# A change to a kernel

A Trainium2 kernel in Tile for eight cores. Each change is traced through the code before it is run; then its result is given, and at the end why.

## The inputs

From the reference program:

~~~python
kernel_name = 'mk_macaron_d2_jaxref_r8_45e3f5'
~~~

The reference program's inputs, by name, type and shape, before any split over the cores:

~~~text
L0_attn_x: bfloat16 [1, 1024, 256]
L0_attn_Wq: bfloat16 [256, 256]
L0_attn_bq: bfloat16 [256]
L0_attn_Wk: bfloat16 [256, 256]
L0_attn_bk: bfloat16 [256]
L0_attn_Wv: bfloat16 [256, 256]
L0_attn_bv: bfloat16 [256]
L0_attn_Wo: bfloat16 [256, 256]
L0_attn_bo: bfloat16 [256]
L0_ffn_gate_w: bfloat16 [2, 256]
L0_ffn_w_gate: bfloat16 [2, 1024, 256]
L0_ffn_w_up: bfloat16 [2, 1024, 256]
L0_ffn_w_down: bfloat16 [2, 256, 1024]
L1_attn_in_proj_w: bfloat16 [1344, 256]
L1_attn_conv_w: bfloat16 [768, 1, 4]
L1_attn_conv_b: bfloat16 [768]
L1_attn_dt_bias: bfloat16 [64]
L1_attn_A_log: bfloat16 [64]
L1_attn_D: bfloat16 [64]
L1_attn_norm_w: bfloat16 [512]
L1_attn_out_proj_w: bfloat16 [256, 512]
L1_ffn_rw1: bfloat16 [256, 128]
L1_ffn_rw2: bfloat16 [128, 8]
L1_ffn_w1: bfloat16 [8, 256, 1024]
L1_ffn_b1: bfloat16 [8, 1024]
L1_ffn_w2: bfloat16 [8, 1024, 256]
L1_ffn_b2: bfloat16 [8, 256]
~~~

## The kernel

This version passes the check below. Parts that the changes do not touch are left out, as marked.

~~~python
from concourse import mybir
import concourse.bass as bass
A = mybir.ActivationFunctionType
AL = mybir.AluOpType
AX = mybir.AxisListType
bf = mybir.dt.bfloat16
f32 = mybir.dt.float32
hf = mybir.dt.float16
u32 = mybir.dt.uint32
PSUM = bass.MemoryType.PSUM
RG = [list(range(8))]
NEG = -1.0e30
STOP = 6
def input_shard_spec():
    ax = ("core_a", "core_b", "hbm")
    s = {"L0_attn_x": (None, ax, None)}
    for n in ("Wq", "Wk", "Wv"):
        s["L0_attn_" + n] = (ax, None)
    for n in ("bq", "bk", "bv"):
        s["L0_attn_" + n] = (ax,)
    return s
class Kern:
    def __init__(self, tc, ins, outs):
        self.tc, self.nc, self.ins, self.outs = tc, tc.nc, ins, outs
    def dep(self, i, on):
        self.tc.add_manual_dep(i.ins, on.ins.name, mybir.DependencyInfo(mybir.DependencyClass.Sync, mybir.DependencyReason.DATA), reason="pace")
    def setup(self, cp):
        nc, ins = self.nc, self.ins
        self.cp = cp
        S, Q, G = nc.sync, nc.scalar, nc.gpsimd
        xb = cp.tile([128, 256], bf, name="xb")
        S.dma_start(out=xb[:], in_=ins["L0_attn_x"][0])
        self.gwn = cp.tile([2, 256], bf, name="gwn")
        Q.dma_start(out=self.gwn[:], in_=ins["L0_ffn_gate_w"][:, :])
        self.WgT = cp.tile([128, 2, 2, 1024], bf, name="WgT")
        self.WuT = cp.tile([128, 2, 2, 1024], bf, name="WuT")
        self.WdT = cp.tile([128, 2, 8, 256], bf, name="WdT")
# ... lines 38 to 40 left out
        self.WoT = cp.tile([128, 2, 256], bf, name="WoT")
        S.dma_start_transpose(out=self.WoT[:], in_=ins["L0_attn_Wo"][:, :])
        self.WinT = cp.tile([128, 2, 1344], bf, name="WinT")
        self.WpT = cp.tile([128, 4, 256], bf, name="WpT")
        self.qkvn = cp.tile([96, 256], bf, name="qkvn")
        for i, n in enumerate(("Wq", "Wk", "Wv")):
            Q.dma_start(out=self.qkvn[32 * i:32 * i + 32, :], in_=ins["L0_attn_" + n][:, :])
        self.b1n = cp.tile([64, 128], bf, name="b1n")
        Q.dma_start(out=self.b1n[:], in_=ins["L1_ffn_b1"].rearrange("e (i f) -> (e i) f", f=128))
        self.bqkv = cp.tile([128, 3, 32], bf, name="bqkv")
        for i, n in enumerate(("bq", "bk", "bv")):
            Q.dma_start(out=self.bqkv[:, i, :], in_=ins["L0_attn_" + n][:].partition_broadcast(128))
        self.bob = cp.tile([128, 256], bf, name="bob")
        Q.dma_start(out=self.bob[:], in_=ins["L0_attn_bo"][:].partition_broadcast(128))
        self.rw1 = cp.tile([128, 2, 128], bf, name="rw1")
        Q.dma_start(out=self.rw1[:], in_=ins["L1_ffn_rw1"].rearrange("(k p) h -> p k h", p=128))
        self.rw2 = cp.tile([128, 8], bf, name="rw2")
        Q.dma_start(out=self.rw2[:], in_=ins["L1_ffn_rw2"][:, :])
        self.bC = cp.tile([40, 256], bf, name="bC")
        self.x = cp.tile([128, 256], f32, name="x0")
        self.idb = cp.tile([128, 128], bf, name="idb")
# ... lines 62 to 64 left out
        self.idh = cp.tile([128, 128], hf, name="idh")
        self.nhalf = cp.tile([128, 1], f32, name="nhalf")
        self.wz = cp.tile([128, 512], bf, name="wz")
# ... lines 68 to 72 left out
        self.dum = cp.tile([128, 2], f32, name="dum")
        nc.vector.memset(self.dum[:], 0.0)
    def table(self, f):
        self.nc.scalar.activation(self.dum[:, 1:2], self.dum[:, 0:1], f)
    def warm(self, p, n):
        for i in range(n):
            self.nc.tensor.matmul(p, lhsT=self.wz[:, 0:128], rhs=self.wz[:, 0:p.shape[-1]], start=True, stop=True)
    def loads1(self, sp):
        nc, ins, cp, S = self.nc, self.ins, self.cp, self.nc.sync
        L = []
        self.Wn = sp.tile([128, 11, 256], bf, name="Wn", bufs=1)
        wi = ins["L1_attn_in_proj_w"]
        L.append(S.dma_start(out=self.Wn[:, 0:10, :], in_=wi[0:1280, :].rearrange("(r p) d -> p r d", p=128)))
        L.append(S.dma_start(out=self.Wn[0:64, 10, :], in_=wi[1280:1344, :]))
        self.Wpn = sp.tile([128, 2, 512], bf, name="Wpn", bufs=1)
        L.append(S.dma_start(out=self.Wpn[:], in_=ins["L1_attn_out_proj_w"].rearrange("(r p) d -> p r d", p=128)))
        self.w2o = cp.tile([128, 8, 256], bf, name="w2o")
        pid = S.partition_id()
        L.append(S.dma_start(out=self.w2o[:], in_=ins["L1_ffn_w2"][bass.ds(pid, 1)].rearrange("e (k p) i -> p (e k) i", p=128)))
        self.b2o = cp.tile([1, 256], bf, name="b2o")
        L.append(S.dma_start(out=self.b2o[:], in_=ins["L1_ffn_b2"][bass.ds(pid, 1), :]))
        L.append(S.dma_start(out=self.bC[0:8, :], in_=ins["L1_ffn_b2"][:, :]))
        cw = ins["L1_attn_conv_w"].rearrange("c o k -> (c o k)")
        cb = ins["L1_attn_conv_b"]
        self.cwb = cp.tile([128, 768, 4], bf, name="cwb")
        L.append(S.dma_start(out=self.cwb[:].rearrange("p c k -> p (c k)"), in_=cw.partition_broadcast(128)))
        self.cbBC = cp.tile([128, 2], bf, name="cbBC")
        L.append(S.dma_start(out=self.cbBC[:], in_=cb[512:768].rearrange("(t p) -> p t", p=128)))
        L.append(S.dma_start(out=self.cbx[0:1, :], in_=cb[0:512].unsqueeze(0)))
        self.hv = cp.tile([128, 3, 64], bf, name="hv")
        for i, n in enumerate(("dt_bias", "A_log", "D")):
            L.append(S.dma_start(out=self.hv[:, i, :], in_=ins["L1_attn_" + n][:].partition_broadcast(128)))
        self.nw = cp.tile([128, 4], bf, name="nw")
        L.append(S.dma_start(out=self.nw[:], in_=ins["L1_attn_norm_w"].rearrange("(c p) -> p c", p=128)))
        self.dep(L[0], self.after_gather)
        self.w1 = cp.tile([128, 8, 2, 1024], bf, name="w1")
        self.w2 = cp.tile([128, 8, 8, 256], bf, name="w2")
        self.loads = L
    def loads2(self, e0, e1, after=None):
        ins, S = self.ins, self.nc.sync
        L = self.loads
        for e in range(e0, e1):
            for d, s, pat in ((self.w1, "L1_ffn_w1", "(k p) i -> p k i"), (self.w2, "L1_ffn_w2", "(k p) i -> p k i")):
                i = S.dma_start(out=d[:, e], in_=ins[s][e].rearrange(pat, p=128))
                self.dep(i, L[-2])
                if after is not None:
                    self.dep(i, after)
                    after = None
                L.append(i)
    def prep_router0(self):
        nc, tc, cp = self.nc, self.tc, self.cp
        with tc.tile_pool(name="pp", bufs=1, space=PSUM) as pp:
            self.gwT = cp.tile([128, 2, 2], bf, name="gwT")
            p = pp.tile([128, 2, 2], bf, name="pg")
            for k in range(2):
                nc.tensor.transpose(p[:, k, :], self.gwn[:, k * 128:(k + 1) * 128], self.idb[:2, :2])
            nc.vector.tensor_copy(self.gwT[:], p[:])
    def prep_attn(self, pp):
        nc, tc, cp = self.nc, self.tc, self.cp
        self.cm = cp.tile([128, 128], bf, name="cm")
# ... lines 133 to 135 left out
        self.WqkT = cp.tile([128, 2, 128], bf, name="WqkT")
        self.WvT = cp.tile([128, 2, 32], bf, name="WvT")
        nc.gpsimd.memset(self.WqkT[:], 0.0)
        p = pp.tile([128, 4, 128], f32, name="pg", bufs=2)[:].rearrange("p a b -> p (a b)").bitcast(bf)[:, 0:192].rearrange("p (k f) -> p k f", k=2)
# ... lines 140 to 144 left out
        oh = cp.tile([128, 32], f32, name="ohb")
# ... lines 146 to 152 left out
        self.bqk = cp.tile([128, 1], f32, name="bqk")
# ... lines 154 to 157 left out
    def prep_ffn1(self, pp):
        nc, tc, cp = self.nc, self.tc, self.cp
        self.iota8 = cp.tile([128, 8], f32, name="iota8")
        nc.gpsimd.iota(self.iota8[:], pattern=[[1, 8]], base=0, channel_multiplier=0, allow_small_or_imprecise_dtypes=True)
        self.onesm = cp.tile([128, 128], bf, name="onesm")
        nc.gpsimd.memset(self.onesm[:], 1.0)
        self.b1c = cp.tile([128, 64], f32, name="b1c")
        if True:
            p = pp.tile([128, 4, 128], f32, name="pu", bufs=2)[:].rearrange("p a b -> p (a b)").bitcast(bf)[:, 0:64]
            nc.tensor.transpose(p, self.b1n[:], self.idb[:64, :64])
            nc.vector.tensor_copy(self.b1c[:], p)
        b1o = cp.tile([128, 8], f32, name="b1o")
        nc.vector.tensor_copy(b1o[:], self.b1c[:, bass.ds(self.pv * 8, 8)])
        self.Go = cp.tile([128, 8], hf, name="Go")
        nc.scalar.activation(self.Go[:], b1o[:], A.Gelu)
    def consts_mamba(self):
        nc, tc, cp = self.nc, self.tc, self.cp
        G = nc.gpsimd
        self.cbx = cp.tile([128, 512], bf, name="cbx")
        G.memset(self.cbx[:], 0.0)
        self.one0 = cp.tile([128, 128], bf, name="one0")
        G.memset(self.one0[:], 0.0)
        G.memset(self.one0[0:1, :], 1.0)
        def tri(nm, up):
            t = cp.tile([128, 128], bf, name=nm)
            G.memset(t[:], 1.0)
            if up:
                G.affine_select(out=t[:], in_=t[:], compare_op=AL.is_ge, fill=0.0, base=0, pattern=[[1, 128]], channel_multiplier=-1)
            else:
                G.affine_select(out=t[:], in_=t[:], compare_op=AL.is_gt, fill=0.0, base=0, pattern=[[-1, 128]], channel_multiplier=1)
            return t
# ... lines 189 to 199 left out
        o = cp.tile([128, 128], bf, name="Uones")
        G.memset(o[:], 1.0)
        self.U.append(o)
        self.m1 = cp.tile([128, 128], bf, name="m1")
        self.m2 = cp.tile([128, 128], bf, name="m2")
# ... lines 205 to 209 left out
    def consts_mamba2(self):
        nc, tc, cp = self.nc, self.tc, self.cp
        G = nc.gpsimd
        self.idr = cp.tile([128, 16, 32], bf, name="idr")
        for b in range(4):
            s = slice(32 * b, 32 * b + 32)
            G.tensor_copy(self.idr[s], self.idb[s, s].unsqueeze(1).to_broadcast([32, 16, 32]))
        self.blk = cp.tile([128, 128], bf, name="blk")
        G.memset(self.blk[:], 0.0)
        self.idz = cp.tile([128, 32, 16], bf, name="idz")
        G.tensor_copy(self.idz[:], self.idr[:].rearrange("p h l -> p l h"))
        G.memset(self.idz[:, 0:1, :], 0.0)
        for b in range(4):
            G.memset(self.blk[32 * b:32 * b + 32, 32 * b:32 * b + 32], 1.0)
        self.later = cp.tile([128, 1], f32, name="later")
        pg = G.partition_id()
        lt8 = cp.tile([128, 8], f32, name="lt8")
        G.memset(lt8[:], 1.0)
        G.memset(lt8[:, 0:1], 0.0)
        G.tensor_copy(self.later[:], lt8[:, bass.ds(pg, 1)])
        self.hall = cp.tile([128, 9, 2, 3], hf, name="hall")
        G.memset(self.hall[:, 0], 0.0)
    def prep_mamba1(self):
        nc, tc, cp = self.nc, self.tc, self.cp
        G = nc.gpsimd
        self.cbf = cp.tile([128, 2], f32, name="cbf")
        G.tensor_copy(self.cbf[:], self.cbBC[:])
        self.hvf = cp.tile([128, 3, 64], f32, name="hvf")
        G.tensor_copy(self.hvf[:], self.hv[:])
        self.nwf = cp.tile([128, 4], f32, name="nwf")
        G.tensor_copy(self.nwf[:], self.nw[:])
    def prep_mamba1b(self):
        nc = self.nc
        G = nc.gpsimd
        nc.scalar.activation(self.hvf[:, 1, :], self.hvf[:, 1, :], A.Exp)
        G.tensor_scalar(self.hvf[:, 1, :], self.hvf[:, 1, :], -1.0, None, op0=AL.mult)
    def turn_mamba(self, bank):
        nc = self.nc
        for k in range(2):
            for r0, r1 in ((0, 4), (4, 8), (8, 11)):
                p = bank()[:].bitcast(bf)
                for r in range(r0, r1):
                    q = 128 if r < 10 else 64
                    nc.tensor.transpose(p[:, (r - r0) * 128:(r - r0) * 128 + q], self.Wn[0:q, r, k * 128:k * 128 + 128], self.idb[:q, :q])
                c0, c1 = r0 * 128, min(r1 * 128, 1344)
                (nc.scalar.copy if k else nc.vector.tensor_copy)(self.WinT[:, k, c0:c1], p[:, 0:c1 - c0])
        for c in range(0, 4, 2):
            p = bank()[:].bitcast(bf)
            for d in range(2):
                for r in range(2):
                    nc.tensor.transpose(p[:, d * 256 + r * 128:d * 256 + r * 128 + 128], self.Wpn[:, r, (c + d) * 128:(c + d) * 128 + 128], self.idb[:])
            for d in range(2):
                nc.vector.tensor_scalar(self.WpT[:, c + d, :], p[:, d * 256:d * 256 + 256], self.nwf[:, c + d:c + d + 1], None, op0=AL.mult)
    def own_ce(self, p):
        nc = self.nc
        self.ce = self.cp.tile([1, 256], bf, name="ce")
        c = p[0:1, 0:256]
        for it in range(8):
            nc.tensor.matmul(c, lhsT=self.Go[:, it:it + 1], rhs=self.w2o[:, it, :], start=(it == 0), stop=(it == 7))
        self.cef = self.cp.tile([1, 256], f32, name="cef")
        nc.scalar.copy(self.cef[:], c)
    def prep_mamba2(self):
        nc, cp = self.nc, self.cp
        self.Wc = cp.tile([128, 4, 2, 768], bf, name="Wc")
        for k in range(4):
            nc.gpsimd.tensor_tensor(self.Wc[:, k], self.WinT[:, :, 512:1280], self.cwb[:, :, k].unsqueeze(1).to_broadcast([128, 2, 768]), op=AL.mult)
    def ln(self, x, sp, pp, p=None):
        nc = self.nc
        st = sp.tile([128, 6], f32, name="st")
        mv = sp.tile([128, 2], f32, name="mv")
        nc.vector.bn_stats(st[:], x[:])
        nc.vector.bn_aggr(mv[:], st[:])
        ve = sp.tile([128, 1], f32, name="ve")
        nc.vector.tensor_scalar(ve[:], mv[:, 1:2], 1e-5, None, op0=AL.add)
        rs = sp.tile([128, 1], f32, name="rs")
        nc.gpsimd.tensor_tensor(rs[:], ve[:], self.nhalf[:], op=AL.pow)
        xnT = sp.tile([128, 2, 128], hf, name="xnT")
        xn = sp.tile([128, 256], hf, name="xnb")
        nc.vector.tensor_scalar(xn[:], x[:], mv[:, 0:1], rs[:, 0:1], op0=AL.subtract, op1=AL.mult)
        if p is None:
            p = pp.tile([128, 2, 128], hf, name="pTb")[:]
        for k in range(2):
            nc.tensor.transpose(p[:, k, :], xn[:, k * 128:(k + 1) * 128], self.idh[:])
        nc.vector.tensor_copy(xnT[:], p[:])
        return xnT
    def ffn0(self, x, xo, tag, early=None, last=None, fill=0, keep=0):
        nc, tc = self.nc, self.tc
        with tc.tile_pool(name="f0s" + tag, bufs=2) as sp, tc.tile_pool(name="f0p" + tag, bufs=1, space=PSUM) as pp:
            if fill:
                self.warm(pp.tile([128, 4, 128], f32, name="pg", bufs=2)[:].rearrange("p a b -> p (a b)"), fill)
            xnT = self.ln(x, sp, pp)
            lg = pp.tile([128, 2], f32, name="lg")
            for k in range(2):
                nc.tensor.matmul(lg[:], lhsT=xnT[:, k, :], rhs=self.gwT[:, k, :], start=(k == 0), stop=(k == 1))
            if early:
                early(pp)
            lgs = sp.tile([128, 2], f32, name="lgs")
            d = sp.tile([128, 4], f32, name="d")
            th = sp.tile([128, 1], f32, name="th")
            co = sp.tile([128, 2], f32, name="co")
            def router1():
                nc.vector.tensor_copy(lgs[:], lg[:])
                nc.vector.tensor_tensor(d[:, 0:1], lgs[:, 0:1], lgs[:, 1:2], op=AL.subtract)
                nc.vector.scalar_tensor_tensor(d[:, 1:2], d[:, 0:1], -1.0, d[:, 0:1], op0=AL.mult, op1=AL.max)
                nc.vector.tensor_scalar(co[:, 0:1], d[:, 0:1], 0.0, None, op0=AL.is_ge)
            def router2():
                nc.scalar.activation(th[:], d[:, 1:2], A.Tanh, scale=0.5)
            def router3():
                nc.vector.tensor_scalar(d[:, 2:3], th[:], 0.25, 0.25, op0=AL.mult, op1=AL.add)
                nc.vector.tensor_tensor(co[:, 0:1], co[:, 0:1], d[:, 2:3], op=AL.mult)
                nc.vector.tensor_tensor(co[:, 1:2], d[:, 2:3], co[:, 0:1], op=AL.subtract)
            ys = [pp.tile([128, 256], f32, name="y%d" % e) for e in range(2)]
            t = sp.tile([128, 256], f32, name="t")
            prev = None
            def down(e, g, h):
                for j in range(4):
                    nc.tensor.matmul(ys[e][:], lhsT=h[:, j, :], rhs=self.WdT[:, e, g * 4 + j, :], start=(g == 0 and j == 0), stop=(g == 1 and j == 3))
                if e == 0 and g == 1:
                    nc.vector.scalar_tensor_tensor(t[:], ys[0][:], co[:, 0:1], x[:], op0=AL.mult, op1=AL.add)
            router1()
            for e in range(2):
                for g in range(2):
                    pg = pp.tile([128, 4, 128], f32, name="pg", bufs=2)
                    pu = pp.tile([128, 4, 128], f32, name="pu", bufs=2)
                    for W, p in ((self.WgT, pg), (self.WuT, pu)):
                        for j in range(4):
                            f0 = (g * 4 + j) * 128
                            for k in range(2):
                                nc.tensor.matmul(p[:, j, :], lhsT=W[:, e, k, f0:f0 + 128], rhs=xnT[:, k, :], start=(k == 0), stop=(k == 1))
                    sg = sp.tile([128, 4, 128], hf, name="sg")
                    nc.scalar.activation(sg[:], pg[:], A.Silu)
                    h = sp.tile([128, 4, 128], hf, name="h", bufs=3)
                    nc.vector.tensor_tensor(h[:], pu[:], sg[:], op=AL.mult)
                    if keep and e == 0:
                        self.warm(ys[1][:], keep)
                    if prev is None:
                        router2()
                        router3()
                    else:
                        down(*prev)
                    prev = (e, g, h)
            if last:
                last()
            down(*prev)
            nc.vector.scalar_tensor_tensor(xo[:], ys[1][:], co[:, 1:2], t[:], op0=AL.mult, op1=AL.add)
    def open_cc(self, dst):
        cm = self.tc.collective(replica_groups=RG, shared_outs=[dst], sems=1)
        return cm, cm.__enter__(), dst
    def send_cc(self, h, src, **kw):
        cm, cc, dst = h
        (r,) = cc.sems
        inc = cc.remote_dma_broadcast_einops(dst, src, remote_sem=r, **kw)
        cc.wait_inc(r, inc, acquire=[dst])
        cm.__exit__(None, None, None)
    def a2a(self, dst, src):
        self.send_cc(self.open_cc(dst[:]), src[:], rearrange="R p S f -> S p R f")
    def open_attn(self):
        self.xall = self.cp.tile([128, 8, 2, 128], hf, name="xall")
        self.xall_cc = self.open_cc(self.xall[:])
    def attn(self, x, xo):
        nc, tc, cp = self.nc, self.tc, self.cp
        xall = self.xall
        with tc.tile_pool(name="ats", bufs=2) as sp:
            xbo = sp.tile([128, 256], f32, name="xbo", bufs=1)
            ctxs = sp.tile([128, 8, 32], hf, name="ctxs", bufs=1)
            ctxr = sp.tile([128, 8, 32], hf, name="ctxr", bufs=1)
            with tc.tile_pool(name="atp", bufs=1, space=PSUM) as pp:
                bank = lambda: pp.tile([128, 512], f32, name="S", bufs=4)
                xnT = self.ln(x, sp, pp, bank()[:].bitcast(hf)[:, 0:256].rearrange("p (k f) -> p k f", k=2))
                self.send_cc(self.xall_cc, xnT[:], repeat="R p k f -> S p R k f")
                self.warm(bank()[:], 8)
                nc.gpsimd.tensor_tensor(xbo[:], x[:], self.bob[:], op=AL.add)
                QT = sp.tile([64, 1024], hf, name="QT", bufs=1)
                KT = sp.tile([64, 1024], hf, name="KT", bufs=1)
                qa = sp.tile([128, 8, 64], hf, name="qa", bufs=1)
                va = sp.tile([128, 8, 2, 17], hf, name="va", bufs=1)
                nc.gpsimd.memset(va[:, :, :, 16:17], 1.0)
                nc.gpsimd.memset(qa[:], 0.0)
                for half in range(2):
                    sl = slice(half * 512, half * 512 + 512)
                    p = bank()
                    for k in range(2):
                        i0 = nc.tensor.matmul(p[:], lhsT=self.WqkT[:, k, :], rhs=xall[:, half * 4:half * 4 + 4, k, :], start=(k == 0), stop=(k == 1))
                        if half == 0 and k == 0:
                            self.after_gather = i0
                    nc.scalar.activation(QT[:, sl], p[0:64, :], A.Identity, bias=self.bqk[0:64, 0:1])
                    nc.vector.tensor_scalar(KT[:, sl], p[64:128, :], self.bqk[64:128, 0:1], None, op0=AL.add)
                p = bank()
                for i in range(8):
                    for k in range(2):
                        nc.tensor.matmul(p[:, 32 * i:32 * i + 32], lhsT=xall[:, i, k, :], rhs=self.WvT[:, k, :], start=(k == 0), stop=(k == 1))
                bv = self.bqkv[:, 2, :].unsqueeze(1).to_broadcast([128, 8, 32]).rearrange("p i (h f) -> p i h f", h=2)
                nc.vector.tensor_tensor(va[:, :, :, 0:16], p[:, 0:256].rearrange("p (i h f) -> p i h f", i=8, h=2), bv, op=AL.add)
                self.loads1(sp)
                self.loads2(0, 4)
                cx = pp.tile([128, 512], f32, name="cx")
                ctx = cx[:, 0:272].rearrange("p (i h f) -> p i h f", i=8, h=2)
                pq = cx[0:64, 272:400]
                mx = sp.tile([128, 8, 2, 2], f32, name="mx", bufs=1)
                def scores(i, c0, w, last):
                    Sh = [bank() for h in range(2)]
                    n = c0 + w
                    wf = w
                    if last:
                        wf = w - 128
                        for h in range(2):
# ... lines 416 to 432 left out
                def queries(i):
                    nc.tensor.matmul(pq, lhsT=self.idh[0:64, 0:64], rhs=QT[:, i * 128:i * 128 + 128], start=True, stop=False)
                    nc.tensor.matmul(pq, lhsT=qa[:, i, :], rhs=self.idh[:], start=False, stop=True)
                    QAs[i] = sp.tile([64, 128], hf, name="QA", bufs=3)
                    nc.scalar.copy(QAs[i][:], pq)
                def probs(i, c0, w, last, tail):
                    STs = [bank() if tail else pp.tile([128, 512], f32, name="ST", bufs=3) for h in range(2)]
# ... lines 440 to 444 left out
                    for h in range(2):
                        P = sp.tile([128, 512], hf, name="P", bufs=12)
# ... lines 447 to 451 left out
                def values(i):
                    for h in range(2):
                        for kt in range(i + 1):
                            nc.tensor.matmul(ctx[:, i, h, :], lhsT=Ps[i, h, kt // 4 * 512][:, (kt % 4) * 128:(kt % 4) * 128 + 128], rhs=va[:, kt, h, :],
                                             start=(kt == 0), stop=(kt == i))
                def finish(i0, i1):
                    rc = sp.tile([128, 4, 2, 1], f32, name="rc")
                    nc.vector.reciprocal(rc[:], ctx[:, i0:i1, :, 16:17])
                    nc.vector.tensor_tensor(ctxs[:, i0:i1, :].rearrange("p i (h f) -> p i h f", h=2), ctx[:, i0:i1, :, 0:16], rc[:].to_broadcast([128, 4, 2, 16]), op=AL.mult)
# ... lines 461 to 465 left out
                N = len(units)
                for k in range(N + 6):
                    if k < N:
                        scores(*units[k])
                    if 1 <= k <= N and units[k - 1][3]:
                        queries(units[k - 1][0])
                    if 0 <= k - 3 < N:
# ... lines 473 to 475 left out
                    if k == N + 2:
                        self.ctx_cc = self.open_cc(ctxr[:])
                    if 0 <= k - 6 < N and units[k - 6][3]:
                        values(units[k - 6][0])
                        if units[k - 6][0] == 4:
                            finish(4, 8)
                finish(0, 4)
                self.send_cc(self.ctx_cc, ctxs[:], rearrange="R p S f -> S p R f")
                self.turn_mamba(bank)
                self.warm(bank()[:], 2)
            self.prep_mamba1b()
            self.table(A.Silu)
            with tc.tile_pool(name="at3", bufs=1, space=PSUM) as pp:
                p = pp.tile([128, 2, 128], hf, name="pc")
# ... lines 490 to 493 left out
                cT = sp.tile([128, 2, 128], hf, name="cT")
                nc.vector.tensor_copy(cT[:], p[:])
                o = pp.tile([128, 256], f32, name="o")
                for k in range(2):
                    nc.tensor.matmul(o[:], lhsT=cT[:, k, :], rhs=self.WoT[:, k, :], start=(k == 0), stop=(k == 1))
                nc.vector.tensor_tensor(xo[:], o[:], xbo[:], op=AL.add)
                self.own_ce(pp.tile([128, 512], f32, name="c"))
    def gather_ce(self):
        nc, tc, cp = self.nc, self.tc, self.cp
        ca = cp.tile([1, 8, 256], bf, name="cea")
        nc.gpsimd.tensor_tensor(self.ce[:], self.cef[:], self.b2o[:], op=AL.add)
        with tc.collective(replica_groups=RG, shared_outs=[ca[:]], sems=1) as cc:
            (r,) = cc.sems
            inc = cc.remote_dma_broadcast_einops(ca[:], self.ce[:], remote_sem=r, repeat="R p f -> S p R f")
            cc.wait_inc(r, inc, acquire=[ca[:]])
        nc.sync.dma_start(out=self.bC[32:40, :], in_=ca[:])
    def ffn1(self, x, xo, tag, mid=None, last=None, fill=0):
        nc, tc = self.nc, self.tc
        with tc.tile_pool(name="f1s" + tag, bufs=2) as sp, tc.tile_pool(name="f1p" + tag, bufs=1, space=PSUM) as pp:
            if fill:
                self.warm(pp.tile([128, 4, 128], f32, name="ph", bufs=3)[:].rearrange("p a b -> p (a b)"), fill)
            xnT = self.ln(x, sp, pp)
            hp = pp.tile([128, 128], f32, name="rt")
            for k in range(2):
                nc.tensor.matmul(hp[:], lhsT=self.rw1[:, k, :], rhs=xnT[:, k, :], start=(k == 0), stop=(k == 1))
            hid = sp.tile([128, 128], hf, name="hid")
            nc.scalar.activation(hid[:], hp[:], A.Gelu)
            def up(u):
                e, g = u // 2, u % 2
                ph = pp.tile([128, 4, 128], f32, name="ph", bufs=3)
                for j in range(4):
                    i0 = (g * 4 + j) * 128
                    for k in range(2):
                        nc.tensor.matmul(ph[:, j, :], lhsT=self.w1[:, e, k, i0:i0 + 128], rhs=xnT[:, k, :], start=(k == 0), stop=(k == 1))
                hb = sp.tile([128, 4, 128], hf, name="hb", bufs=3)
                nc.vector.tensor_tensor(hb[:], ph[:], self.b1c[:, u * 4:u * 4 + 4].unsqueeze(2).to_broadcast([128, 4, 128]), op=AL.add)
                h = sp.tile([128, 4, 128], hf, name="h", bufs=4)
                nc.scalar.activation(h[:], hb[:], A.Gelu)
                return e, g, h
            lg = sp.tile([128, 8], f32, name="lg")
            mx = sp.tile([128, 8], f32, name="mx")
            ix = sp.tile([128, 8], u32, name="ix")
            ixf = sp.tile([128, 8], f32, name="ixf")
            oh = sp.tile([128, 2, 8], bf, name="oh")
            dl = sp.tile([128, 8], f32, name="dl")
            th = sp.tile([128, 8], f32, name="th8")
            dn = sp.tile([128, 8], f32, name="dn")
            ex = sp.tile([128, 8], f32, name="ex")
            sm = sp.tile([128, 1], f32, name="sm")
            rsm = sp.tile([128, 1], f32, name="rsm")
            wg = sp.tile([128, 2], f32, name="wg")
            c = sp.tile([128, 8], f32, name="c")
            c1 = sp.tile([128, 8], f32, name="c1")
            V = nc.vector
            def route1():
                lp = pp.tile([128, 8], f32, name="rt")
                nc.tensor.matmul(lp[:], lhsT=hid[:], rhs=self.rw2[:], start=True, stop=True)
                V.tensor_copy(lg[:], lp[:])
                V.max_with_indices(mx[:], ix[:], lg[:])
                V.tensor_scalar(dl[:], mx[:], mx[:, 0:1], None, op0=AL.subtract)
                nc.scalar.activation(th[:], dl[:], A.Tanh, scale=0.5)
                V.tensor_copy(ixf[:], ix[:])
            def route2():
                for k in range(2):
                    V.tensor_scalar(oh[:, k, :], self.iota8[:], ixf[:, k:k + 1], None, op0=AL.is_equal)
                V.tensor_scalar(dn[:], th[:], -1.0, 1.0, op0=AL.mult, op1=AL.add)
                V.reciprocal(dn[:], dn[:])
                V.scalar_tensor_tensor(ex[:], th[:], 1.0, dn[:], op0=AL.add, op1=AL.mult)
                V.tensor_reduce(sm[:], ex[:], axis=AX.X, op=AL.add)
            def route3():
                V.reciprocal(rsm[:], sm[:])
                V.tensor_scalar(wg[:], ex[:, 0:2], rsm[:, 0:1], 0.5, op0=AL.mult, op1=AL.mult)
                V.tensor_scalar(c1[:], oh[:, 0, :], wg[:, 0:1], None, op0=AL.mult)
                V.scalar_tensor_tensor(c[:], oh[:, 1, :], wg[:, 1:2], c1[:], op0=AL.mult, op1=AL.add)
            pre = [up(0)]
            route1()
# ... lines 570 to 573 left out
            cm = sp.tile([128, 40], bf, name="cmx")
            nc.gpsimd.memset(cm[:], 0.0)
            nc.gpsimd.tensor_copy(cm[:, 0:8], c[:])
            if mid:
                mid()
            accs = [x]
            ye = {}
            ca = sp.tile([128, 8, 16], bf, name="ca", bufs=1)
            def counts():
                cnt = pp.tile([128, 16], f32, name="rt")
                nc.tensor.matmul(cnt[:], lhsT=self.onesm[:], rhs=oh[:].rearrange("p k e -> p (k e)"), start=True, stop=True)
                cs = sp.tile([128, 16], bf, name="cs")
                nc.vector.tensor_scalar(cs[:], cnt[:], 1.0, None, op0=AL.min)
                with tc.collective(replica_groups=RG, shared_outs=[ca[:]], sems=1) as cc:
                    (r,) = cc.sems
                    inc = cc.remote_dma_broadcast_einops(ca[:], cs[:], remote_sem=r, repeat="R p f -> S p R f")
                    cc.wait_inc(r, inc, acquire=[ca[:]])
            def down(e, g, h):
                if g == 0:
                    ye[e] = pp.tile([128, 256], f32, name="y", bufs=2)
                for j in range(4):
                    nc.tensor.matmul(ye[e][:], lhsT=h[:, j, :], rhs=self.w2[:, e, g * 4 + j, :], start=(g == 0 and j == 0), stop=(g == 1 and j == 3))
                if g == 1:
                    na = xo if e == 7 else sp.tile([128, 256], f32, name="acc")
                    nc.vector.scalar_tensor_tensor(na[:], ye.pop(e)[:], c[:, e:e + 1], accs[-1][:], op0=AL.mult, op1=AL.add)
                    accs.append(na)
            def others():
                act = sp.tile([128, 16], f32, name="act")
                nc.vector.tensor_reduce(act[:], ca[:].rearrange("p r f -> p f r"), axis=AX.X, op=AL.max)
                t1 = sp.tile([128, 8], f32, name="t1")
                t2 = sp.tile([128, 8], f32, name="t2")
                nc.vector.tensor_scalar(t1[:], act[:, 0:8], wg[:, 0:1], None, op0=AL.mult)
                nc.vector.scalar_tensor_tensor(t2[:], act[:, 8:16], wg[:, 1:2], t1[:], op0=AL.mult, op1=AL.add)
                nc.vector.tensor_tensor(cm[:, 32:40], t2[:], c[:], op=AL.subtract)
            def others2():
                pm = pp.tile([40, 128], bf, name="rt")
                nc.tensor.transpose(pm[:], cm[:], self.idb[:])
                cmT = sp.tile([40, 128], bf, name="cmT")
                nc.vector.tensor_copy(cmT[:], pm[:])
                return cmT
            def others3(cmT):
                yb = pp.tile([128, 256], f32, name="rt")
                nc.tensor.matmul(yb[:], lhsT=cmT[:], rhs=self.bC[:], start=True, stop=True)
                na = sp.tile([128, 256], f32, name="acc")
                nc.vector.tensor_tensor(na[:], yb[:], accs[-1][:], op=AL.add)
                accs.append(na)
            queue = list(pre)
            for u in range(2, 16):
# ... lines 622 to 631 left out
                if u == 15:
                    others3(cmT)
            if last:
                last()
            down(*queue[14])
            down(*queue[15])
    def open_halo(self):
        self.hall_cc = self.open_cc(self.hall[:, 1:9])
    def mamba(self, x, xo):
        nc, tc, cp = self.nc, self.tc, self.cp
        V, G, T, AC = nc.vector, nc.gpsimd, nc.tensor, nc.scalar
        pv = self.pv
        q8 = lambda t: t.rearrange("p (h f) -> p h f", f=8)
        hb = lambda t: t.unsqueeze(2).to_broadcast([128, 64, 8])
        with tc.tile_pool(name="mas", bufs=1) as sp, tc.tile_pool(name="map", bufs=1, space=PSUM) as pp:
            bank = lambda nm, bufs=1: pp.tile([128, 512], f32, name=nm, bufs=bufs)
            xp = sp.tile([128, 2, 131], hf, name="xp")
            self.warm(bank("y")[:], 10)
            xnT = self.ln(x, sp, pp, bank("A")[:].bitcast(hf)[:, 0:256].rearrange("p (k f) -> p k f", k=2))
            hs = sp.tile([128, 2, 3], hf, name="hs")
            V.tensor_copy(hs[:], xnT[:, :, 125:128])
            self.send_cc(self.hall_cc, hs[:], repeat="R p k f -> S p R k f")
            Sr = sp.tile([128, 8, 80], bf, name="Sr")
            Sr_cc = self.open_cc(Sr[:])
            G.tensor_copy(xp[:, :, 3:131], xnT[:])
            pd = bank("A")
            for k in range(2):
                T.matmul(pd[:, 128:192], lhsT=xnT[:, k, :], rhs=self.WinT[:, k, 1280:1344], start=(k == 0), stop=(k == 1))
            gd = bank("gd")
            for k in range(2):
                T.matmul(gd[:], lhsT=xnT[:, k, :], rhs=self.WinT[:, k, 0:512], start=(k == 0), stop=(k == 1))
            px = bank("px")
            T.matmul(px[:], lhsT=self.one0[:], rhs=self.cbx[:], start=True, stop=False)
            for k in range(2):
                T.matmul(px[:], lhsT=xp[:, k, 3:131], rhs=self.Wc[:, 3, k, 0:512], start=False, stop=False)
            zt = sp.tile([128, 64], f32, name="zt")
            z = sp.tile([128, 64], f32, name="z")
            V.tensor_tensor(zt[:], pd[:, 128:192], self.hvf[:, 0, :], op=AL.add)
            V.tensor_scalar(z[:], zt[:], 60.0, None, op0=AL.min)
            AC.activation(z[:], z[:], A.Exp)
            AC.activation(z[:], z[:], A.Ln, bias=1.0)
            dt = sp.tile([128, 64], f32, name="dt")
            V.tensor_tensor(dt[:], z[:], zt[:], op=AL.max)
            V.tensor_scalar(dt[:], dt[:], 100.0, 0.0, op0=AL.min, op1=AL.max)
            Adt = sp.tile([128, 64], f32, name="Adt")
            Ah = sp.tile([128, 2, 64], bf, name="Ah")
# ... lines 678 to 680 left out
            at = sp.tile([128, 64], f32, name="at")
            th = sp.tile([128, 2, 64], bf, name="th")
            AC.activation(at[:], Adt[:], A.Exp)
            V.tensor_copy(th[:, 0], at[:])
            V.tensor_tensor(th[:, 1], at[:], th[:, 0], op=AL.subtract)
            dc = bank("dc")
            for i in range(7):
                for j in range(2):
                    T.matmul(dc[:, i * 64:i * 64 + 64], lhsT=self.U[i][:], rhs=Ah[:, j, :], start=(j == 0), stop=(j == 1))
            de = sp.tile([128, 7, 64], f32, name="de")
            AC.activation(de[:], dc[:, 0:448].rearrange("p (i h) -> p i h", i=7), A.Exp)
            self.table(A.Silu)
            V.tensor_copy(xp[:, :, 0:3], self.hall[:, bass.ds(pv, 1)].rearrange("p o k f -> p (o k) f"))
            LT = sp.tile([128, 64, 32], bf, name="LT")
            R = sp.tile([128, 4, 2, 32, 16], bf, name="R")
            for g in (3, 0, 1, 2):
                for j in range(2):
                    (G if g == 3 else V).tensor_tensor(R[:, g, j], self.idz[:], th[:, j, 16 * g:16 * g + 16].unsqueeze(1).to_broadcast([128, 32, 16]), op=AL.mult)
            BC = sp.tile([128, 2, 128], bf, name="BC")
            pbc = bank("pbc")
            for t in range(2):
                p = pbc[:, 128 * t:128 * t + 128]
                for kk in range(4):
                    for k in range(2):
                        T.matmul(p, lhsT=self.Wc[:, kk, k, 512 + 128 * t:640 + 128 * t], rhs=xp[:, k, kk:kk + 128],
                                 start=(kk == 0 and k == 0), stop=(kk == 3 and k == 1))
            for t in range(2):
                AC.activation(BC[:, t, :], pbc[:, 128 * t:128 * t + 128], A.Silu, bias=self.cbf[:, t:t + 1])
            dtd = sp.tile([128, 64], f32, name="dtd")
            G.tensor_tensor(dtd[:], dt[:], de[:, 5, :], op=AL.mult)
            Sx = sp.tile([128, 8, 80], bf, name="Sx")
            G.tensor_scalar(Sx[:].bitcast(f32)[:, :, 32:40], de[:, 6, :].rearrange("p (s h) -> p s h", s=8), self.later[:, 0:1], None, op0=AL.mult)
            pas = {}
            def spread(g):
                pas[g] = bank("pa", 2)
                for j in range(2):
                    T.matmul(pas[g][:], lhsT=self.blk[:], rhs=R[:, g, j].rearrange("p l h -> p h l"), start=(j == 0), stop=(j == 1))
            def lscan(g):
                L = LT[:, 16 * g:16 * g + 16, :]
                V.tensor_tensor_scan(L.rearrange("p h l -> p (h l)"), pas[g][:], self.idr[:].rearrange("p h l -> p (h l)"), 0.0, op0=AL.mult, op1=AL.add)
            spread(0)
            for kk in range(3):
                for k in range(2):
                    T.matmul(px[:], lhsT=xp[:, k, kk:kk + 128], rhs=self.Wc[:, kk, k, 0:512], start=False, stop=(kk == 2 and k == 1))
            xt = sp.tile([128, 512], bf, name="xt")
# ... lines 726 to 732 left out
            Bt = sp.tile([128, 128], bf, name="Bt")
            V.tensor_copy(Bt[:], pb)
            xw = sp.tile([128, 3, 512], bf, name="xw")
            V.tensor_tensor(q8(xw[:, 2]), q8(xt[:]), hb(dtd[:]), op=AL.mult)
            GT = sp.tile([128, 128], bf, name="GT")
            GD = sp.tile([128, 32], bf, name="GD")
# ... lines 739 to 744 left out
            xdt = sp.tile([128, 512], bf, name="xdt")
            G.tensor_tensor(q8(xdt[:]), q8(xt[:]), hb(dt[:]), op=AL.mult)
            self.send_cc(Sr_cc, Sx[:], rearrange="R p S f -> S p R f")
            Hx = sp.tile([128, 8, 64], bf, name="Hx")
            G.memset(Hx[:, 0, :], 0.0)
            Hr = sp.tile([128, 8, 64], bf, name="Hr")
            Hr_cc = self.open_cc(Hr[:])
            AC.copy(GT[:], pg[:, 0:128])
            sg = sp.tile([128, 512], bf, name="sg")
# ... lines 754 to 756 left out
            G12 = sp.tile([128, 2, 128], bf, name="G12")
# ... lines 758 to 761 left out
            def mask(g):
                MTs[g] = sp.tile([128, 16, 32], bf, name="MT", bufs=4)
                V.tensor_tensor(MTs[g][:], LT[:, 16 * g:16 * g + 16, :], GD[:].unsqueeze(1).to_broadcast([128, 16, 32]), op=AL.mult)
            def diag(g):
                for h in range(16):
                    hh = g * 16 + h
                    for b in range(4):
                        s = slice(32 * b, 32 * b + 32)
                        T.matmul(y[g // 2][s, hh % 32 * 8:hh % 32 * 8 + 8], lhsT=MTs[g][s, h, :], rhs=xdt[s, hh * 8:hh * 8 + 8], start=True, stop=True)
            mask(0)
# ... lines 772 to 777 left out
            d0 = sp.tile([128, 8, 8, 8], f32, name="d0")
            Sc = sp.tile([128, 64, 8], bf, name="Sc")
            Hs = sp.tile([128, 64, 8], f32, name="Hs")
            flat = lambda t: t.rearrange("n q c -> n (q c)")
            for i in range(2):
                h4, q32 = slice(4 * i, 4 * i + 4), slice(32 * i, 32 * i + 32)
                AC.copy(Sc[:, q32].rearrange("n q c -> n c q"), Sr[:, :, q32])
                V.tensor_copy(d0[:, h4], Sr[:].bitcast(f32)[:, :, 32 + 4 * i:36 + 4 * i].rearrange("n c h -> n h c").unsqueeze(2).to_broadcast([128, 4, 8, 8]))
            for i in range(2):
                h4, q32 = slice(4 * i, 4 * i + 4), slice(32 * i, 32 * i + 32)
                V.tensor_tensor_scan(flat(Hs[:, q32]), d0[:, h4].rearrange("n h f c -> n (h f c)"), flat(Sc[:, q32]), 0.0, op0=AL.mult, op1=AL.add)
                AC.copy(Hx[:, 1:8, q32], Hs[:, q32].rearrange("n q c -> n c q")[:, 0:7])
            self.send_cc(Hr_cc, Hx[:], rearrange="R p S f -> S p R f")
            Eg = sp.tile([128, 3, 512], bf, name="Eg")
            xD = sp.tile([128, 512], bf, name="xD")
            G.tensor_tensor(q8(xD[:]), q8(xt[:]), hb(self.hvf[:, 2, :]), op=AL.mult)
            for i in range(2):
                G.tensor_tensor(q8(Eg[:, i]), q8(sg[:]), hb(de[:, 2 * i, :]), op=AL.mult)
            off = []
            for i, tag in enumerate(("A", "dc")):
                p = bank(tag)
                T.matmul(p[:], lhsT=G12[:, i], rhs=xw[:, i], start=True, stop=True)
                t = sp.tile([128, 512], bf, name="po%d" % i)
# ... lines 801 to 806 left out
            mask(3)
            po = bank("px")
            T.matmul(po[:], lhsT=BC[:, 1, :], rhs=Hr[:].rearrange("n r q -> n (r q)"), start=True, stop=True)
            diag(3)
            pos = sp.tile([128, 512], bf, name="pos")
            AC.copy(pos[:], po[:])
            ys = sp.tile([128, 512], bf, name="ys")
            for i in range(2):
                AC.copy(ys[:, 256 * i:256 * i + 256], y[i][:, 0:256])
            V.tensor_tensor(xD[:], xD[:], sg[:], op=AL.mult)
            V.tensor_tensor(q8(Eg[:, 2]), q8(sg[:]), hb(de[:, 4, :]), op=AL.mult)
            t = [sp.tile([128, 512], bf, name="t%d" % i) for i in range(4)]
            V.tensor_tensor(t[0][:], off[0][:], Eg[:, 0], op=AL.mult)
            V.tensor_tensor(t[2][:], pos[:], Eg[:, 2], op=AL.mult)
            V.tensor_tensor(t[1][:], off[1][:], Eg[:, 1], op=AL.mult)
            V.tensor_tensor(t[0][:], t[0][:], xD[:], op=AL.add)
            V.tensor_tensor(t[3][:], ys[:], sg[:], op=AL.mult)
            V.tensor_tensor(t[1][:], t[1][:], t[2][:], op=AL.add)
            V.tensor_tensor(t[3][:], t[3][:], t[0][:], op=AL.add)
            yv = sp.tile([128, 512], bf, name="yv")
            V.tensor_tensor(yv[:], t[1][:], t[3][:], op=AL.add)
            ss = sp.tile([128, 1], f32, name="ss")
            AC.activation(t[2][:], yv[:], A.Square, accum_out=ss[:])
            self.table(A.Gelu)
            p = bank("A")[:].bitcast(bf)[:, 0:512].rearrange("p (k f) -> p k f", k=4)
            for k in range(4):
                T.transpose(p[:, k, :], yv[:, k * 128:k * 128 + 128], self.idb[:])
            yT = sp.tile([128, 4, 128], bf, name="yT")
            V.tensor_copy(yT[:], p)
            V.tensor_scalar(ss[:], ss[:], 1.0 / 512.0, 1e-5, op0=AL.mult, op1=AL.add)
            rs = sp.tile([128, 1], f32, name="rs2")
            G.tensor_tensor(rs[:], ss[:], self.nhalf[:], op=AL.pow)
            o = bank("gd")[:, 0:256]
            for k in range(4):
                T.matmul(o, lhsT=yT[:, k, :], rhs=self.WpT[:, k, :], start=(k == 0), stop=(k == 3))
            V.scalar_tensor_tensor(xo[:], o, rs[:, 0:1], x[:], op0=AL.mult, op1=AL.add)
    def output(self, x):
        nc, tc, cp = self.nc, self.tc, self.cp
        xb = cp.tile([128, 256], bf, name="xob")
        nc.vector.tensor_copy(xb[:], x[:])
        xa = cp.tile([128, 8, 256], bf, name="xoa")
        with tc.collective(replica_groups=RG, shared_outs=[xa[:]], sems=1) as cc:
            (r,) = cc.sems
            inc = cc.remote_dma_broadcast_einops(xa[:], xb[:], remote_sem=r, repeat="R p f -> S p R f")
            cc.wait_inc(r, inc, acquire=[xa[:]])
        nc.sync.dma_start(out=self.outs[0].rearrange("b (r p) d -> p (b r) d", p=128), in_=xa[:])
    def run(self):
        tc = self.tc
        with tc.tile_pool(name="cp", bufs=1) as cp, tc.manual_schedule():
            self.pv = self.nc.vector.partition_id()
            self.setup(cp)
            x = self.x
            n = [0]
            def nxt():
                n[0] += 1
                return cp.tile([128, 256], f32, name="x%d" % n[0])
            def early(pp):
                self.prep_attn(pp)
                self.prep_ffn1(pp)
                self.table(A.Silu)
                self.consts_mamba()
            def before_attn():
                self.table(A.Exp)
                self.open_attn()
            def before_mamba():
                self.nc.scalar.preload_act_table_set("natural_log_exp_and_others")
                self.open_halo()
            self.prep_router0()
            xo = nxt(); self.ffn0(x, xo, "a", early, before_attn, 4, 4); x = xo
            if STOP >= 2:
                xo = nxt(); self.attn(x, xo); x = xo
            if STOP >= 3:
                xo = nxt(); self.ffn0(x, xo, "b", lambda pp: (self.gather_ce(), self.consts_mamba2()), lambda: self.table(A.Gelu), 3); x = xo
            if STOP >= 4:
                xo = nxt(); self.ffn1(x, xo, "a", self.prep_mamba2, before_mamba, 5); x = xo
            if STOP >= 5:
                xo = nxt(); self.mamba(x, xo); x = xo
            if STOP >= 6:
                xo = nxt(); self.ffn1(x, xo, "b", fill=0); x = xo
            self.output(x)
def kernel(tc, ins, outs):
    Kern(tc, ins, outs).run()
~~~

## The check

Each version is built for the chip and then run in the instruction-level simulator with its race detector on. The run must end, and the outputs must be finite and agree with the reference within bounds. A version can fail by a data race, a semaphore race, a deadlock, NaN or inf, wrong values, a read of memory that it has not written, or a refusal by the build. The simulator fills memory that was never written with NaN and refuses most reads of bytes that still belong to an earlier tile. Tile gives a tile its slot at its first write; tiles of one tag take their slots in the order in which the code first writes them, while other ready work may be reordered; a deadlock over slots is found when the kernel is built. The race detector takes semaphore waits and drains, with what follows from them, as order. Queue order serves between TensorE's matmuls and transposes, except in the row-tile case below; on another engine it does not order a compute instruction's write after an earlier compute instruction's read, whatever the distance. It also counts as data races, when nothing orders them, two engines on one PSUM bank and 32-partition quadrant, reads included; two matmuls from different row tiles of one tiling mode into one bank and quadrant; and two Pool instructions in which different Q7 cores both read or both write the same 16 partitions, the cores being counted from each operand's start partition. A wait on an engine's compute instruction covers its earlier compute instructions. Most reads of SBUF or PSUM bytes last written under another tensor's name are refused, padding included.

## Change 1, to the kernel above

~~~diff
--- before.py
+++ after.py
@@ -279,10 +279,8 @@
         mv = sp.tile([128, 2], f32, name="mv")
         nc.vector.bn_stats(st[:], x[:])
         nc.vector.bn_aggr(mv[:], st[:])
-        ve = sp.tile([128, 1], f32, name="ve")
-        nc.vector.tensor_scalar(ve[:], mv[:, 1:2], 1e-5, None, op0=AL.add)
         rs = sp.tile([128, 1], f32, name="rs")
-        nc.gpsimd.tensor_tensor(rs[:], ve[:], self.nhalf[:], op=AL.pow)
+        nc.gpsimd.tensor_scalar(rs[:], mv[:, 1:2], 1e-5, -0.5, op0=AL.add, op1=AL.pow)
         xnT = sp.tile([128, 2, 128], hf, name="xnT")
         xn = sp.tile([128, 256], hf, name="xnb")
         nc.vector.tensor_scalar(xn[:], x[:], mv[:, 0:1], rs[:, 0:1], op0=AL.subtract, op1=AL.mult)
@@ -337,9 +335,12 @@
                             for k in range(2):
                                 nc.tensor.matmul(p[:, j, :], lhsT=W[:, e, k, f0:f0 + 128], rhs=xnT[:, k, :], start=(k == 0), stop=(k == 1))
                     sg = sp.tile([128, 4, 128], hf, name="sg")
-                    nc.scalar.activation(sg[:], pg[:], A.Silu)
                     h = sp.tile([128, 4, 128], hf, name="h", bufs=3)
-                    nc.vector.tensor_tensor(h[:], pu[:], sg[:], op=AL.mult)
+                    n = 2 if e == 1 and g == 1 else 4
+                    for j in range(0, 4, n):
+                        nc.scalar.activation(sg[:, j:j + n], pg[:, j:j + n], A.Silu)
+                    for j in range(0, 4, n):
+                        nc.vector.tensor_tensor(h[:, j:j + n], pu[:, j:j + n], sg[:, j:j + n], op=AL.mult)
                     if keep and e == 0:
                         self.warm(ys[1][:], keep)
                     if prev is None:
@@ -525,6 +526,11 @@
                     i0 = (g * 4 + j) * 128
                     for k in range(2):
                         nc.tensor.matmul(ph[:, j, :], lhsT=self.w1[:, e, k, i0:i0 + 128], rhs=xnT[:, k, :], start=(k == 0), stop=(k == 1))
+                if u == 15:
+                    h = sp.tile([128, 4, 128], hf, name="h", bufs=4)
+                    for j in range(4):
+                        nc.scalar.activation(h[:, j, :], ph[:, j, :], A.Gelu, bias=self.b1c[:, u * 4 + j:u * 4 + j + 1])
+                    return e, g, h
                 hb = sp.tile([128, 4, 128], hf, name="hb", bufs=3)
                 nc.vector.tensor_tensor(hb[:], ph[:], self.b1c[:, u * 4:u * 4 + 4].unsqueeze(2).to_broadcast([128, 4, 128]), op=AL.add)
                 h = sp.tile([128, 4, 128], hf, name="h", bufs=4)
@@ -840,16 +846,18 @@
             for k in range(4):
                 T.matmul(o, lhsT=yT[:, k, :], rhs=self.WpT[:, k, :], start=(k == 0), stop=(k == 3))
             V.scalar_tensor_tensor(xo[:], o, rs[:, 0:1], x[:], op0=AL.mult, op1=AL.add)
+    def open_out(self):
+        self.xa = self.cp.tile([128, 8, 256], bf, name="xoa")
+        self.xa_cc = self.open_cc(self.xa[:])
     def output(self, x):
-        nc, tc, cp = self.nc, self.tc, self.cp
-        xb = cp.tile([128, 256], bf, name="xob")
-        nc.vector.tensor_copy(xb[:], x[:])
-        xa = cp.tile([128, 8, 256], bf, name="xoa")
-        with tc.collective(replica_groups=RG, shared_outs=[xa[:]], sems=1) as cc:
-            (r,) = cc.sems
-            inc = cc.remote_dma_broadcast_einops(xa[:], xb[:], remote_sem=r, repeat="R p f -> S p R f")
-            cc.wait_inc(r, inc, acquire=[xa[:]])
-        nc.sync.dma_start(out=self.outs[0].rearrange("b (r p) d -> p (b r) d", p=128), in_=xa[:])
+        nc = self.nc
+        if STOP < 6:
+            xb = self.cp.tile([128, 256], bf, name="xob")
+            nc.vector.tensor_copy(xb[:], x[:])
+            x = xb
+            self.open_out()
+        self.send_cc(self.xa_cc, x[:], repeat="R p f -> S p R f")
+        nc.sync.dma_start(out=self.outs[0].rearrange("b (r p) d -> p (b r) d", p=128), in_=self.xa[:])
     def run(self):
         tc = self.tc
         with tc.tile_pool(name="cp", bufs=1) as cp, tc.manual_schedule():
@@ -882,7 +890,7 @@
             if STOP >= 5:
                 xo = nxt(); self.mamba(x, xo); x = xo
             if STOP >= 6:
-                xo = nxt(); self.ffn1(x, xo, "b", fill=0); x = xo
+                xo = cp.tile([128, 256], bf, name="x6"); self.ffn1(x, xo, "b", last=self.open_out); x = xo
             self.output(x)
 def kernel(tc, ins, outs):
     Kern(tc, ins, outs).run()
~~~

### Trace

1. The hunks in order.
 - `ln`: drops the `ve` tile and the VectorE add. `rs` is now written by one GpSimd `tensor_scalar` on `mv[:, 1:2]` with immediates 1e-5 and -0.5.
 - `ffn0`: for e=1, g=1 the Silu and the multiply run as two halves over `pg`, `sg`, `pu`, `h`. A local `n` is new.
 - `ffn1`, `up`: at u=15, four Gelu activations read `ph` with bias columns of `b1c` and write `h`. `hb` is not used there.
 - `open_out`/`output`: the collective on `xoa` is opened separately, and the `xob` copy goes when STOP is 6.
 - `run`: the last `xo` is a bf16 tile `x6` in `cp`, and `last=self.open_out`.

2. `ln`. Old: `rs = pow(ve, nhalf)` with ve = var + 1e-5. New: `op0=AL.add, op1=AL.pow`, giving (var + 1e-5)^-0.5, the same value. The order of operands matters: scalar1 is 1e-5 for add and scalar2 is -0.5 for pow, which matches. Is it legal on GpSimd? Both operands are SBUF f32 [128,1]; the Trainium skill's ban concerns PSUM, and none is touched. GpSimd already runs `tensor_scalar` in `prep_mamba1b` and `pow` in the mamba tail. The skill does not list which operations GpSimd's tensor_scalar takes, so the pair add/pow keeps a small residue of doubt, with no printed line against it.

3. Who orders the read of `mv` in `ln`? `nc.vector.bn_aggr(mv[:], st[:])` writes all of `mv`; GpSimd now reads column 1. Before, the chain was VectorE to VectorE (`ve`) to GpSimd. The wait that went with `ve` is replaced by a dependency on `mv` itself, tracked by tile access. The next reader, `xn`'s `tensor_scalar`, reads `mv[:, 0:1]` and `rs`, so VectorE waits for GpSimd. `mv` is released only after both readers. The core split on GpSimd is from partition 0 for both input and output, so no two cores share 16 partitions. `nhalf` has no reader left in `ln`, but `rs2` in mamba still reads it. Closed by the `mv[:]` operand being visible to the tracker.

4. `ffn0` split. For (e,g) = (0,0), (0,1), (1,0), n=4: `range(0, 4, 4)` gives j=0 alone, the whole tile as before. For (1,1), n=2: j=0 and 2. ScalarE writes sg[:,0:2], then sg[:,2:4]; VectorE writes h[:,0:2], then h[:,2:4]. All four blocks are covered, and shapes agree at [128,2,128].
 Can ScalarE on `pg` meet TensorE or VectorE in one bank? `pg` is 4·128·4 = 2048 bytes, one bank, and `pu` another. The matmuls into both are traced before the activation. ScalarE reads only `pg`, VectorE only `pu`. `sg` is first written before `h` in every trip, so slot order is unchanged. The down matmuls read `h[:, j, :]` for j=0..3, and each half has a writer.

5. Does the local `n` disturb a name in `ffn0`? The nested functions `router1..3` and `down` use e, g, h, j, co, d, th, t; none reads `n`. The inner `for j in range(0, 4, n)` rebinds the outer `j`, which is not read after it; `down` has its own j.

6. `up(15)`: e=7, g=1, i0 runs from 512 to 896 for j=0..3. Bias columns are `u * 4 + j` = 60, 61, 62, 63, inside `b1c` of [128,64]. The old broadcast used columns 60:64 with column 60+j for block j, the same pairing. `b1c` is f32 SBUF, written by `nc.vector.tensor_copy(self.b1c[:], p)` in `prep_ffn1`, and a [128,1] pointer bias is one of the forms the skill gives for ACTIVATE. The value is gelu(ph + b) without the fp16 rounding of `hb`, so it can only come closer to the reference.

7. Slots in `ffn1` after this. `h` at u=15 uses name "h", bufs=4, the same shape and dtype as the other site, so it is the 16th tile of that tag and needs the tile of u=11 released. The down calls between are partly left out, but the slot demand is one `h` per u either way. `hb` simply has 15 tiles rather than 16. `ph` has 3 slots: u=15's reader is now ScalarE four times instead of VectorE once. Could TensorE write that bank meanwhile? The eight matmuls of `ph` precede the activations, and the later `y` tiles are other live PSUM tiles, hence other banks. The ScalarE and VectorE pair no longer touches `ph` together. No new ring of waits follows: the activations wait only for matmuls and an `h` slot.

8. `x6`. In `down`, `na = xo if e == 7`: `scalar_tensor_tensor(na[:], ye..., c[:, e:e + 1], accs[-1][:], ...)` reads an f32 PSUM tile and an f32 accumulator, and writes bf16 [128,256] into SBUF. That is an elementwise write, not a reduction; `queue[14]` has g=0 and `queue[15]` has g=1, so the write to xo occurs once, at the end. Is `accs[-1]` ever the bf16 tile? No: it is appended last, and no `down` follows. Rounding once to bf16 equals the old f32 result plus copy. The name: `nxt()` yields x1 (ffn0 a), x2 (attn), x3, x4, x5 (mamba), and x0 is in setup, so "x6" is free.

9. Early opening. `last()` runs after the u loop and before `down(*queue[14])`. `self.xa` is a fresh `cp` tile with bufs=1, so no earlier reader or writer holds its bytes, and remote writes into it after the open land on memory nobody here uses until the final DMA. Is another collective open then? `counts` opens and exits inside its own `with`; `others` reads `ca`, then `others2` and `others3(cmT)` follow, and `others3` is called at u=15, so `counts` has exited before `last`. Where `counts` is called is left out, but this dataflow fixes it before `last`.

10. The send. `self.send_cc(self.xa_cc, x[:], repeat="R p f -> S p R f")`: `x` is `x6`, [128,256], and `dst` is [128,8,256]. Source and destination are both bf16, shapes as before. The source is written by the last `down`, so the remote DMA must wait for VectorE through the tracked write. `cc.wait_inc(r, inc, acquire=[dst])` with dst = xa precedes the output DMA, which reads `self.xa[:]`. This collective waits on its semaphore r once. The pool `f1sb` closes between open and exit; `before_mamba` with `open_halo` crosses the closing of `f1sa` in the same manner, with `hall` also in `cp`.

11. Could the open collective hang? Between `open_out` and the send there are eight down matmuls and one VectorE write on each core, none waiting for a peer. Every core runs the same sequence. With STOP = 6 the branch `if STOP < 6` is skipped, so `open_out` runs exactly once and `xa_cc` exists.

12. Space in `cp`: `xob` (512 B) disappears, `x6` takes 512 B where an f32 tile took 1024 B, and `xoa` stays. Growth is negative. `ve` also disappears from the scratch pools.

13. Weighing: every moved read has its writer under the same name, every half is covered, and the collective opens after the previous one has closed. The riskiest new access is the remote write into `xa` from peers while `ffn1` still computes; it is closed by `self.xa = self.cp.tile(...)` being untouched memory and by `wait_inc(..., acquire=[dst])` before the only reader. The remaining doubt is the GpSimd add/pow pair. The forecast is a pass.

Verdict before the run: it passes the check (chance of passing: 85 in 100).

### Result

The version was refused by the build.

~~~text
AssertionError: tensor_scalar on nc.gpsimd: op0=add and op1=pow must each be one of bypass, add, subtract, mult, max, min, is_equal, is_gt, is_ge, is_le, is_lt, the Pool engine's TENSOR_SCALAR op set (neuron-cc: NCC_IXCG966 "Instruction engine check failed (Pool)"; a bit-vector op pair is a Vector-engine-only form there, NCC_IBIR766). not_equal and the bit-vector ops run on nc.vector.tensor_scalar; divide, pow, mod and abs_max on neither engine's tensor_scalar
~~~

## Trying a fix

The message refuses a `tensor_scalar` on `nc.gpsimd` with op0=add and op1=pow: add is in the Pool set it lists, pow is not, and it says neither engine's `tensor_scalar` takes pow. The line is the new `nc.gpsimd.tensor_scalar(rs[:], mv[:, 1:2], 1e-5, -0.5, op0=AL.add, op1=AL.pow)` in `ln`. Step 2 left this pair as a doubt, but took as support the mult in `prep_mamba1b` and the pow in mamba, which is a `tensor_tensor`. A repair can take the power through `tensor_tensor` with `self.nhalf`, the form the passing kernel built. The add can stay a GpSimd `tensor_scalar`, writing `rs`, so that the VectorE instruction and `ve` stay removed. The other printed `tensor_scalar` calls on GpSimd use mult only, so none needs mending.

~~~diff
--- before.py
+++ after.py
@@ -281,5 +281,6 @@
         nc.vector.bn_aggr(mv[:], st[:])
         rs = sp.tile([128, 1], f32, name="rs")
-        nc.gpsimd.tensor_scalar(rs[:], mv[:, 1:2], 1e-5, -0.5, op0=AL.add, op1=AL.pow)
+        nc.gpsimd.tensor_scalar(rs[:], mv[:, 1:2], 1e-5, None, op0=AL.add)
+        nc.gpsimd.tensor_tensor(rs[:], rs[:], self.nhalf[:], op=AL.pow)
         xnT = sp.tile([128, 2, 128], hf, name="xnT")
         xn = sp.tile([128, 256], hf, name="xnb")
~~~

The add alone is in the listed Pool set, and the `tensor_tensor` pow with `nhalf` built before. The new risk is `rs` written twice and read in place: both instructions start at partition 0, so each Q7 core keeps its own partitions, and the tracked accesses order the pair. No tile is added. A fault in the split Silu, `up(15)` or the early `open_out` could have been hidden by the refusal, but the printed lines show none, so a pass is likely. Chance of passing: 88 in 100.

The patched version passed the check.

The build accepts the add and the pow as separate GpSimd instructions, and the check passes with every other hunk in place, none of which was tested alone. The patched version was not run on a chip. The patch cures the fault. It gives up the fusion into one instruction and keeps the removal of `ve` and of the VectorE add; the add could also stay on VectorE, as before the change.

## Why change 1 failed

The deciding rule, which the build's message gives, is that an operation has to be legal for the instruction that carries it on the engine that runs it. The kernel before the change was protected because `ln` carried its power in `nc.gpsimd.tensor_tensor(rs[:], ve[:], self.nhalf[:], op=AL.pow)`, with the exponent in a tile, and left the second operation of its `tensor_scalar` unused.

On a chip. The build refuses this version, so no program exists and nothing reaches a chip.

The trace in hindsight. Step 2 went wrong. It supported legality with "GpSimd already runs `tensor_scalar` in `prep_mamba1b` and `pow` in the mamba tail", two facts about two different instructions. No printed line of the kernel before the change pairs `pow` with a `tensor_scalar` on any engine.

The printed hint was the detour itself. Both uses of `pow` shown keep a tile `nhalf` as exponent, and both do the addition beforehand in a VectorE `tensor_scalar`. In `ln` that VectorE instruction leaves its second operation unused (its second scalar is `None`), yet the power is left to GpSimd; in the mamba tail both operations are already taken by `mult` and `add`. This pointed to a limit without proving it. The patched version shows that only the power needed the detour: its addition runs as a GpSimd `tensor_scalar`. Step 13 still kept the pair as a mere remaining doubt.

Step 7 also says that the ScalarE and VectorE pair "no longer touches `ph` together". They did not before either: VectorE alone read `ph`, and ScalarE read `hb` in SBUF. Step 6 says that leaving out the fp16 rounding of `hb` "can only come closer to the reference". One rounding fewer does not guarantee that for every value, since rounding errors can cancel; it only makes a large difference unlikely. Neither sentence had a part in the failure.

To carry over. When a change moves an operation into another instruction or onto another engine, or fuses two operations into one instruction, check each operation against that instruction's own set on that engine; a `tensor_tensor` with `pow` on GpSimd does not make `pow` legal in `tensor_scalar`.
